# A change to a kernel

A Trainium2 kernel in raw Bass. Each change is traced through the code before it is run; then its result is given, and at the end why.

## The inputs

The reference program's inputs, by name, type and shape:

~~~text
x: float32 [8, 256, 128]
ctx_1024: float32 [8, 256, 128]
L0_attn_W_dkv: float32 [128, 32]
L0_attn_W_uk: float32 [32, 512]
L0_attn_W_uv: float32 [32, 512]
L0_attn_W_dq: float32 [128, 64]
L0_attn_W_uq: float32 [64, 512]
L0_attn_W_qr: float32 [64, 256]
L0_attn_W_kr: float32 [128, 32]
L0_attn_W_out: float32 [512, 128]
L0_attn_idx_wq: float32 [128, 256]
L0_attn_idx_wk: float32 [128, 64]
L0_attn_idx_w: float32 [4]
L0_attn_raw_delta: float32 [16]
L0_ffn_gate_w: float32 [8, 128]
L0_ffn_w1: float32 [8, 128, 512]
L0_ffn_b1: float32 [8, 512]
L0_ffn_w2: float32 [8, 512, 128]
L0_ffn_b2: float32 [8, 128]
~~~

## The kernel

This version passes the check below. Parts that the changes do not touch are left out, as marked.

~~~python
from contextlib import ExitStack
import numpy as np
import concourse.bass as bass
from concourse import mybir
from concourse.mybir import EngineType
ALU = mybir.AluOpType
ACT = mybir.ActivationFunctionType
F32 = mybir.dt.float32
BF16 = mybir.dt.bfloat16
U32 = mybir.dt.uint32
F32R = mybir.dt.float32r
I32 = mybir.dt.int32
AX = mybir.AxisListType.X
NB, L, DM = 8, 256, 128
NH, CKV, DR, DH, CQ = 8, 32, 32, 64, 64
WIN, FAR = 64, 32
NIH = 4
RH, RD = 16, 8
NE, FF = 8, 512
TQ = 16
NT = L // TQ
T0 = WIN // TQ
SLOTS = TQ * FAR
SW = 96 + 4 * FAR
SCALE = (DH + DR) ** -0.5
# ... lines 26 to 53 left out
def plan():
    at, free = {}, [(step, s) for step in range(2, NB) for s in TILE_SLOTS] + [(NB, s) for s in END_SLOTS]
# ... lines 56 to 61 left out
    gather, first, second, third = {}, {}, {}, {}
# ... lines 63 to 72 left out
def constants():
# ... lines 74 to 77 left out
    def cut(t, n):
# ... lines 79 to 88 left out
    two = lambda a, b: np.stack([a, b], 3).reshape(128, -1)
# ... lines 90 to 101 left out
    scale = base[None, None, :] ** (t[..., None] / 512.0)
# ... lines 103 to 128 left out
class Sig:
    def __init__(self, sem, per, lead=0):
        self.sem, self.per, self.lead = sem, per, lead
    def at(self, n, k):
        return (n + self.lead) * self.per + k
class Own:
    def __init__(self, eng, sig):
        self.eng, self.sig, self.n, self.k = eng, sig, 0, 0
    def batch(self, s, n):
        self.n = n
        if s < 0:
            assert self.k in (0, self.sig.per), (self.sig.sem.name, self.k, self.sig.per)
            self.k = 0
    def did(self, ins):
        ins.then_inc(self.sig.sem, 1)
        self.k += 1
        return self.k
    def wait(self, k):
        self.eng.wait_ge(self.sig.sem, self.sig.at(self.n, k))
# ... lines 148 to 153 left out
        self.first, self.last = (isinstance(n, int) and n == k for k in (0, NB - 1))
# ... lines 155 to 158 left out
C_BY = "".join(by for _, by in C_USES)
def build(nc, io, out):
    ctx = ExitStack()
    with ctx:
        sb = lambda name, shape, dt=F32: ctx.enter_context(nc.sbuf_tensor(name, shape, dt))
        pb = lambda name: ctx.enter_context(nc.psum_tensor(name, [128, 512], F32))
        def sig(name, per, lead=0):
            return Sig(ctx.enter_context(nc.semaphore(name)), per, lead)
        con = constants()
        cat, parts = {}, []
        at = 0
# ... lines 170 to 180 left out
        C = lambda name, rows=128: cst[0:rows, cat[name][0]:cat[name][1]]
# ... lines 182 to 192 left out
        idxw = sb("idxw", [128, NIH])
# ... lines 194 to 206 left out
        ra, rb = sb("ra", [128, NIH, 128]), sb("rb", [64, NIH, 192])
        sa, sbb = sb("sa", [128, 128]), sb("sbb", [64, 192])
# ... lines 209 to 213 left out
        g1, g2 = sb("g1", [128, 256]), sb("g2", [128, 256])
# ... lines 215 to 225 left out
        rot_t = g1[:, 0:192]
# ... lines 227 to 229 left out
        nmx, lsum, rls = sb("nmx", [128, 2]), sb("lsum", [128, 2]), sb("rls", [128, 2])
        pp = sb("pp", [128, 2, SW])
        ppn = sb("ppn", [128, 2, SW])
# ... lines 233 to 251 left out
        before, ones = sb("before", [128, 128], BF16), sb("ones", [128, 128], BF16)
# ... lines 253 to 267 left out
        bG, bS = pb("bG"), pb("bS")
# ... lines 269 to 284 left out
        s_prep = sig("s_prep", 14)
        s_rot, s_sin, s_dl = (sig(n, 1) for n in ("s_rot", "s_sin", "s_dl"))
        s_zero = sig("s_zero", 1)
        s_pass = sig("s_pass", 0)
        a_full = sig("a_full", 15, 2)
        a_free = sig("a_free", 15, 2)
        own_aa = sig("own_aa", 6, 1)
        a_soft = sig("a_soft", 3, 1)
        own_va = sig("own_va", 10, 1)
        own_vq, v_q = sig("own_vq", 8), sig("v_q", 1)
        top_a, top_b = sig("top_a", 11, 1), sig("top_b", 11, 1)
        a_slot = sig("a_slot", 2, 1)
        own_ga = sig("own_ga", 24, 1)
        g_kv, g_q = sig("g_kv", 1, 1), sig("g_q", 2, 1)
        g_spl, g_top = sig("g_spl", 5, 1), sig("g_top", 1, 1)
        o_ready = sig("o_ready", 6, 2)
        g_full = sig("g_full", 12, 2)
        g_out = sig("g_out", 12, 1)
        s_full = sig("s_full", 16, 1)
        s_max = sig("s_max", 16, 1)
        s_exp = sig("s_exp", 16, 1)
        s_rec = sig("s_rec", 16, 1)
        s_nrm = sig("s_nrm", 16, 1)
# ... lines 308 to 311 left out
        c_freeV = sig("c_freeV", C_BY.count("V"), 1)
        r_ks, r_qs = sig("r_ks", 2, 1), sig("r_qs", 2, 1)
        r_k, r_q = sig("r_k", 1, 1), sig("r_q", 1, 1)
        ln_st, ln_rs, ln_root = (sig(n, 2, 1) for n in ("ln_st", "ln_rs", "ln_root"))
        own_vc = sig("own_vc", 14, 1)
# ... lines 317 to 345 left out
        def flip_bank(g, k):
            return (bS, bM)[tile_no(g, k) % 2][:, 0:128] if alone(g, k - 2) else bR[:, 128:256]
        def second_bank(g, k):
            return bW[tile_no(g, k) % 2] if alone(g, k) else bR
        def program(stage_a, stage_b, stage_c, stage_d, tile_list, fetch, tile, collect, summed, means, normed, dense_first, dense_second, dense_end):
# ... lines 351 to 370 left out
            for step in range(-2, NB + 1):
                def batch(k):
                    n = step + k
                    return Inst(n, n % 2, n // 2) if 0 <= n < NB else None
                for s in range(NS):
# ... lines 376 to 381 left out
                    def part(q):
# ... lines 383 to 432 left out
        def _(sp):
            for s_ in d_put + d_out:
                sp.sem_inc(s_.sem, s_.per * s_.lead)
            def load(group, count, pairs):
                for dst, src in pairs:
                    sp.dma_start(dst, src).then_inc(group.sem, 16)
                assert 16 * len(pairs) == count
            at_ = cat["ident"]
            raw = io["raw_delta"].rearrange("(o n) -> o n", o=1)
# ... lines 442 to 461 left out
            def stage_a(s, i):
# ... lines 463 to 466 left out
                if s == 13:
                    row = slots_dram[i.par]
                    put = row[0:128 * FAR].rearrange("(p j) -> p j", j=FAR)
                    sp.wait_ge(a_slot.sem, a_slot.at(i.n, 2))
# ... lines 471 to 473 left out
                if s == 17:
                    row = slots_dram[i.par]
                    sp.wait_ge(d_put[i.par].sem, d_put[i.par].at(i.half, 32))
                    sp.wait_ge(o_ready.sem, o_ready.at(i.n - 1, 6))
                    sp.dma_start(sidx[:, :], row.rearrange("(o n) -> o n", o=1).broadcast_to([128, (L - WIN) * FAR])).then_inc(d_idx[i.par].sem, 16)
                if s == 17:
                    sp.wait_ge(a_free.sem, a_free.at(i.n, 10))
# ... lines 481 to 483 left out
            def stage_b(s, i):
# ... lines 485 to 488 left out
                if s == int(s) + 0.25 and T0 <= int(s) + 1 < NT:
                    g = int(s) + 1 - T0
                    sp.wait_ge(g_out.sem, g_out.at(i.n, g + 1))
# ... lines 492 to 571 left out
            for s_ in d_out:
                sp.wait_ge(s_.sem, s_.at(NB // 2 - 1, 16))
        @block.gpsimd
        def _(pool):
            for s_ in (own_ga, g_kv, g_q, g_spl, own_gc, r_k, r_q, r_v):
                pool.sem_inc(s_.sem, s_.per * s_.lead)
            nc.gpsimd.memset(kdn[:, :, 32:96], 0.0).then_inc(s_zero.sem, 1)
            nc.gpsimd.memset(cnm[:, :, :, :], 0.0).then_inc(s_zero.sem, 1)
            nc.gpsimd.memset(high[:, :], 0xFFFFF000).then_inc(s_zero.sem, 1)
            nc.gpsimd.memset(zt, 0.0).then_inc(s_zero.sem, 1)
            pool.wait_ge(s_zero.sem, 4)
            pool.wait_ge(s_rot.sem, 1)
            TT = nc.gpsimd.tensor_tensor
            oa = Own(pool, own_ga)
            oc = Own(pool, own_gc)
            hv = lambda ap: ap.rearrange("p (h a d) -> p h a d", a=2, d=16)
            def stage_a(s, i):
                oa.batch(s, i.n)
                if s == 6:
                    pool.wait_ge(a_soft.sem, a_soft.at(i.n, 3))
                    pool.wait_ge(a_full.sem, a_full.at(i.n - 1, 11))
                    pool.wait_ge(g_spl.sem, g_spl.at(i.n - 1, 5))
                    a = oa.did(TT(ktab[:, :, 32:64], kr[:, :, :], ka[:, :, :], ALU.add))
                    b = oa.did(TT(ktab[:, :, 64:80], kr[:, :, 16:32], ka[:, :, 16:32], ALU.add))
                    b = oa.did(TT(ktab[:, :, 80:96], kr[:, :, 0:16], ka[:, :, 0:16], ALU.add))
                    c = oa.did(nc.gpsimd.tensor_copy(kdn[:, :, 0:32], ktab[:, :, 0:32]))
# ... lines 598 to 601 left out
                    TT(kdn[:, :, 96:128], kg1[:, :, :], kg2[:, :, :], ALU.add).then_inc(g_kv.sem, 1)
                if s in (7, 9):
                    t = (s - 7) // 2
                    if i.first and t == 1:
# ... lines 606 to 608 left out
                        pool.sem_inc(own_ga.sem, 9)
                        oa.k += 9
                        pool.sem_inc(g_q.sem, 1)
# ... lines 612 to 614 left out
                    a = oa.did(TT(pr[:, t, :], pr[:, t, :], pa[:, t, :], ALU.add))
# ... lines 616 to 618 left out
                    for kind in range(2):
# ... lines 620 to 623 left out
                        a = oa.did(TT(hv(g1[:, :]), n4, c4, ALU.mult))
                        for h in range(2):
                            b = oa.did(TT(hv(g2[:, :])[:, :, h, :], n4[:, :, 1 - h, :], s4[:, :, h, :], ALU.mult))
                        oa.wait(b)
                        u, v = (g[:, :].rearrange("p (h d) -> p h d", d=32) for g in (g1, g2))
                        if kind == 0:
                            oa.did(TT(qn[:, t, :, 32:64], u, v, ALU.add))
                            oa.did(TT(qn[:, t, :, 64:96], u, v, ALU.add))
                        else:
                            TT(qn[:, t, :, 96:128], u, v, ALU.add).then_inc(g_q.sem, 1)
                if s == 11:
# ... lines 635 to 637 left out
                    pool.wait_ge(g_top.sem, g_top.at(i.n, 1))
                    TT(krest[:, :], table, ktop[:, :], ALU.subtract).then_inc(g_spl.sem, 1)
                    pool.wait_ge(g_spl.sem, g_spl.at(i.n, 1))
                    two = lambda ap: ap.rearrange("p (t c) -> p t c", t=2)
# ... lines 642 to 644 left out
                    nc.gpsimd.tensor_copy(kstk[0:64, i.par, :, :], two(ktop[0:64, :])).then_inc(g_spl.sem, 1)
                    pool.wait_ge(g_spl.sem, g_spl.at(i.n, 4))
                    nc.gpsimd.tensor_copy(kstk[64:128, i.par, :, :], two(krest[0:64, :])).then_inc(g_spl.sem, 1)
# ... lines 648 to 650 left out
            def rotate(dst, src, cos, sin, t1, t2, done):
                cs, sn = (C(n).rearrange("p (t c) -> p t c", t=2) for n in (cos, sin))
                pairs = lambda ap: ap.rearrange("p t (c e) -> p t c e", e=2)
                oc.did(TT(t1[:, :, :], src, cs, ALU.mult))
                oc_last = None
                TT(pairs(t2[:, :, :])[:, :, :, 0], pairs(src)[:, :, :, 1], pairs(sn)[:, :, :, 0], ALU.mult)
                oc_last = oc.did(TT(pairs(t2[:, :, :])[:, :, :, 1], pairs(src)[:, :, :, 0], pairs(sn)[:, :, :, 1], ALU.mult))
                oc.wait(oc_last)
                TT(dst, t1[:, :, :], t2[:, :, :], ALU.add).then_inc(done.sem, 1)
            def stage_c(s, i):
                oc.batch(-1 if s < FIRST_C else 0, i.n)
# ... lines 662 to 666 left out
                if s == 0:
                    pool.wait_ge(c_av.sem, c_av.at(i.n - 1, 2))
                    pool.sem_inc(s_pass.sem, 1)
# ... lines 670 to 708 left out
            def summed(n):
# ... lines 710 to 717 left out
                os_.wait(os_.did(TT(a, rows[:, 0, :, :], rows[:, 1, :, :], ALU.add)))
                TT(a, a, x2[:, n, :, :], ALU.add).then_inc(f_sum.sem, 1)
# ... lines 720 to 736 left out
        def _(pe):
            for s_ in (a_full, g_full, s_full, m_full, c_full, c_av, r_full):
                pe.sem_inc(s_.sem, s_.per * s_.lead)
# ... lines 740 to 752 left out
            flip(bS[:, 128:136], gate[:, :], NE).then_inc(w_full.sem, 1)
# ... lines 754 to 785 left out
            def stage_a(s, i):
                p = i.par
                def bank(u):
                    if u >= 2:
                        pe.wait_ge(a_free.sem, a_free.at(i.n, u - 1))
                    else:
                        pe.wait_ge(a_free.sem, a_free.at(i.n - 1, 14 + u))
                    return bW[(u + p) % 2]
                full = lambda ins: ins.then_inc(a_full.sem, 1)
                if s == 0:
# ... lines 796 to 800 left out
                    if i.first:
                        absorb()
                if s == 1:
                    w = bank(1)
                    if i.first:
                        pe.wait_ge(d_late.sem, LATE)
                    pe.wait_ge(a_free.sem, a_free.at(i.n, 1))
# ... lines 808 to 811 left out
                if s == 1.5:
                    w = bank(2)
                    full(MM(w[:, 0:192], iwk[:, :], xT[:, 0:192], start=True, stop=True))
                    if i.first:
                        query_weights()
                if s == 3:
                    pe.wait_ge(a_free.sem, a_free.at(i.n, 3))
# ... lines 819 to 835 left out
                if s in (5, 5.5):
                    if i.first:
# ... lines 838 to 841 left out
                if s == 6:
# ... lines 843 to 846 left out
                    if i.first:
# ... lines 848 to 862 left out
            def gather(i, tile):
                p, g = i.par, tile - T0
                if tile % 2 == 0:
                    pe.wait_ge(o_ready.sem, o_ready.at(i.n, g // 2 + 1))
                if g == 0:
                    pe.wait_ge(g_spl.sem, g_spl.at(i.n, 5))
                pe.wait_ge(g_out.sem, g_out.at(i.n, g))
# ... lines 870 to 873 left out
                else:
                    products = [(kspl[:, p, part, :], 0) for part in range(2)]
                if pair >= 4:
                    products.append((kstk[:, p, 1, :], 1))
                for n, (table, kt) in enumerate(products):
                    last = MM(w[0:96, :], table, oh[:, pair % 2, kt, SLOTS * (tile % 2):SLOTS * (tile % 2) + SLOTS],
                              start=(n == 0), stop=(n == len(products) - 1))
                last.then_inc(g_full.sem, 1)
            def scores(i, tile):
                p, g = i.par, tile - T0
                if tile == 0 or tile > T0:
                    pe.wait_ge(s_max.sem, s_max.at(i.n, tile))
                else:
                    pe.wait_ge(s_exp.sem, s_exp.at(i.n, tile))
                o = 0
                q = qall[:, p, 128 * tile:128 * tile + 128]
                if tile < T0:
                    MM(bS[:, o:o + 96], q, kd[:, p, 0:96], start=True, stop=True).then_inc(s_full.sem, 1)
                    return
                k0 = 32 * ((tile - T0) // 2)
                MM(bS[:, o:o + 96], q, kd[:, p, k0:k0 + 96], start=True, stop=True, skip_group_check=True)
                pe.wait_ge(g_out.sem, g_out.at(i.n, g + 1))
                for c in range(4):
                    last = MM(bS[32 * c:32 * c + 32, o + 96:o + SW], qall[0:96, p, 128 * tile + 32 * c:128 * tile + 32 * c + 32],
                              gs[:, g % 2, 128 * c:128 * c + 128], start=True, stop=True, skip_group_check=True)
                last.then_inc(s_full.sem, 1)
            def far_latents(i, tile):
                g = tile - T0
                pe.wait_ge(d_lat[g % 2].sem, d_lat[g % 2].at(i.n, 16 * (g // 2 + 1)))
                flip(bM[:, LATENT:LATENT + 128], vstk[:, g % 2, :], 128)
            def turn(i, tile):
                pe.wait_ge(s_nrm.sem, s_nrm.at(i.n, tile + 1))
                w = ppn[:, tile % 2, :]
                if tile < T0:
                    return flip(bM[0:96, 0:128], w[:, 0:96], 128)
                flip(bM[:, 0:128], w[:, 0:128], 128)
                return flip(bM[:, 128:256], w[:, 96:SW], 128)
            def weigh(i, tile):
                g, p = tile - T0, i.par
# ... lines 913 to 924 left out
            def stage_b(s, i):
                if s < 0:
                    return
                if s == 0:
                    pe.wait_ge(a_free.sem, a_free.at(i.n, 15))
                if s == int(s):
                    if s < NT:
                        scores(i, s)
                    if T0 <= s + 1 < NT:
# ... lines 934 to 938 left out
                if 1 <= s <= NT + 1:
                    pe.wait_ge(m_out.sem, m_out.at(i.n, s - 1))
                    pe.sem_inc(s_pass.sem, 1)
# ... lines 942 to 945 left out
                    if T0 < s <= NT:
# ... lines 947 to 950 left out
            def stage_c(s, i):
                p = i.par
                def emptied(use, n=i.n):
                    u = C_AT[use]
                    f = c_freeA if C_BY[u] == "A" else c_freeV
# ... lines 956 to 969 left out
                if s in (-2, -1.5):
# ... lines 971 to 974 left out
                    pe.wait_ge(r_ks.sem, r_ks.at(i.n, 2))
# ... lines 976 to 1000 left out
                if s in (4.5, 9):
                    t = s // 9
                    w = bank(f"queries{int(t)}")
                    pe.wait_ge(r_qs.sem, r_qs.at(i.n, 2))
# ... lines 1005 to 1024 left out
            def stage_d(s, i):
# ... lines 1026 to 1032 left out
                if s == 2 and i.n in DENSE:
                    pe.sem_inc(r_full.sem, 1)
# ... lines 1035 to 1055 left out
            def first(g, k):
# ... lines 1057 to 1135 left out
        def _(act):
            for s_ in (a_free, a_soft, own_aa, s_exp, m_out, c_freeA, c_ret, ln_rs, own_ac, r_ex, own_ad, f_rs):
                act.sem_inc(s_.sem, s_.per * s_.lead)
            AC = nc.scalar.activation
            copy = nc.scalar.copy
            act.wait_ge(d_delta.sem, DELTA)
            AC(dl[:, 1, :], dl[:, 0, :], ACT.Exp, scale=-1.0).then_inc(s_sin.sem, 1)
            act.wait_ge(s_dl.sem, 1)
            AC(dl[:, 4, :], dl[:, 2, :], ACT.Sin).then_inc(s_sin.sem, 1)
            AC(dl[:, 5, :], dl[:, 3, :], ACT.Sin).then_inc(s_sin.sem, 1)
            nc.scalar.preload_act_table_set("natural_log_exp_and_others")
            def empty(k, pairs):
                act.wait_ge(w_full.sem, k)
                for dst, src in pairs:
                    last = copy(dst, src)
# ... lines 1151 to 1153 left out
            empty(3, [(wdqT[:, :], bS[0:CQ, 0:128]), (gateT[:, :], bS[:, 128:136])])
            def absorbed():
                act.wait_ge(w_full.sem, 4)
                heads = absq[:, :].rearrange("q (c j n) -> q j c n", j=2, n=CKV)
                for j in range(2):
                    last = AC(heads[:, j, :, :], (bM, bC)[j][0:CQ, 0:128].rearrange("q (c n) -> q c n", c=4), ACT.Copy,
                              scale=SCALE)
                last.then_inc(w_free.sem, 1)
            oa = Own(act, own_aa)
            oc = Own(act, own_ac)
            def stage_a(s, i):
                p = i.par
                full = lambda u: act.wait_ge(a_full.sem, a_full.at(i.n, u + 1))
                free = lambda ins: ins.then_inc(a_free.sem, 1)
                ring = lambda u: bW[(u + p) % 2]
                oa.batch(s, i.n)
                if s == 0:
                    full(0)
                    free(copy(xT[:, :], ring(0)[:, 0:256]))
                    if i.first:
# ... lines 1174 to 1177 left out
                if s == 1.5:
                    full(2)
                    free(copy(kiT[:, :], ring(2)[:, 0:192]))
                    if i.first:
                        empty(5, [(wq_all[:, :], bG[:, :])])
                if s == 3:
                    for r in range(2):
                        full(3 + r)
                        if r == 0:
                            act.wait_ge(own_va.sem, own_va.at(i.n, 0))
                        free(AC(ra[:, r::2, :], ring(3 + r)[:, 0:256].rearrange("p (c n) -> p c n", c=2), ACT.Relu))
                if s == 4.5:
                    for r in range(2):
                        full(5 + r)
                        free(AC(rb[:, r::2, :], ring(5 + r)[0:64, 0:384].rearrange("p (c n) -> p c n", c=2), ACT.Relu))
                if s in (5, 5.5):
                    for t in [int(2 * s) - 10]:
                        full(7 + t)
# ... lines 1196 to 1199 left out
                        k = oa.did(AC(pa[:, t, :], w[:, 256:512], ACT.Abs))
                        free(AC(pr[:, t, :], w[:, 256:512], ACT.Relu))
                        oa.wait(k)
                        k = oa.did(AC(pa[:, t, :], pa[:, t, :], ACT.Exp, scale=-1.0))
                        oa.wait(k)
                        AC(pa[:, t, :], pa[:, t, :], ACT.Ln, bias=1.0).then_inc(a_soft.sem, 1)
                if s == 6:
# ... lines 1207 to 1210 left out
                    if not i.first:
                        act.wait_ge(d_ck.sem, d_ck.at(i.n - 1, 16 * len(WINDOWS)))
                    copy(ktab[:, :, 0:32], kv[:, :, 0:32])
                    k = oa.did(AC(ka[:, :, :], kv[:, :, 32:64], ACT.Abs))
                    free(AC(kr[:, :, :], kv[:, :, 32:64], ACT.Relu))
                    oa.wait(k)
                    k = oa.did(AC(ka[:, :, :], ka[:, :, :], ACT.Exp, scale=-1.0))
                    oa.wait(k)
                    AC(ka[:, :, :], ka[:, :, :], ACT.Ln, bias=1.0).then_inc(a_soft.sem, 1)
                if s == 7 and i.first:
# ... lines 1221 to 1223 left out
                if s == 9:
                    full(10)
                    copy(kd[:, p, :], ring(10)[:, 0:256]).then_inc(a_free.sem, 1)
                if s in (12, 12.5, 14, 14.5):
                    t = (int(s) - 12) // 2
                    for hg in [int(2 * s) % 2]:
                        u = 11 + 2 * t + hg
                        full(u)
                        dst = qall[:, p, 1024 * t:1024 * t + 1024].rearrange("p (t h) -> p h t", h=NH)[:, 4 * hg:4 * hg + 4, :]
                        free(copy(dst, ring(u)[:, :].rearrange("p (h t) -> p h t", h=4)))
            def stage_b(s, i):
                p = i.par
                if s < 0:
                    return
                if s == int(s):
                    if s < NT:
                        act.wait_ge(s_max.sem, s_max.at(i.n, s + 1))
                        act.wait_ge(s_nrm.sem, s_nrm.at(i.n, s - 1))
                        w = 96 if s < T0 else SW
                        AC(pp[:, s % 2, 0:w], bS[:, 0:w] if s < T0 else pp[:, s % 2, :], ACT.Exp, scale=1.0 if s < T0 else -1.0,
                           bias=nmx[:, s % 2:s % 2 + 1], accum_out=lsum[:, s % 2:s % 2 + 1]).then_inc(s_exp.sem, 1)
                    return
                if s > int(s) + 0.25:
                    return
                s = int(s)
                if 1 <= s <= NT + 1:
                    act.wait_ge(m_full.sem, m_full.at(i.n, s))
                    if s <= T0:
# ... lines 1252 to 1254 left out
                    if T0 < s <= NT:
# ... lines 1256 to 1263 left out
            def rsqrt_start(i, k):
                act.wait_ge(ln_st.sem, ln_st.at(i.n, k))
                m = oc.did(AC(lnv[:, 1, :], lnv[:, 0, :], ACT.Ln))
                oc.wait(m)
                AC(lnv[:, 2, :], lnv[:, 1, :], ACT.Exp, scale=-0.5).then_inc(ln_rs.sem, 1)
            def stage_c(s, i):
                full = lambda use: act.wait_ge(c_full.sem, c_full.at(i.n, C_AT[use] + 1))
                free = lambda ins: ins.then_inc(c_freeA.sem, 1)
                oc.batch(-1 if s < FIRST_C else 0, i.n)
# ... lines 1273 to 1286 left out
                if s in (4.5, 9):
                    full("queries0" if s == 4.5 else "queries1")
                    for v in range(4):
                        last = AC(qV[:, :, v, :], bC[:, :].rearrange("p (g c) -> p g c", g=4), ACT.Copy,
                                  scale=C("variant")[:, v:v + 1])
# ... lines 1292 to 1298 left out
            od = Own(act, own_ad)
            def stage_d(s, i):
                if s == 0:
                    act.wait_ge(r_lg.sem, r_lg.at(i.n, 1))
                    AC(ex[:, :, :], lg[:, :, :], ACT.Exp).then_inc(r_ex.sem, 1)
# ... lines 1304 to 1307 left out
            def tile(g, k, q):
                if q == (0 if alone(g, k) else 1) and 0 <= k + 1 < GROUPS[g][1]:
# ... lines 1310 to 1314 left out
                    for f in range(4):
                        last = AC(ht[:, t % 2, f, :], w[:, 128 * f:128 * f + 128], ACT.Relu,
# ... lines 1317 to 1322 left out
            def means(n):
                act.wait_ge(f_st.sem, f_st.at(n, 1))
                od.batch(-1, n)
                od.wait(od.did(AC(fln[:, 1, :], fln[:, 0, :], ACT.Ln)))
                AC(fln[:, 2, :], fln[:, 1, :], ACT.Exp, scale=-0.5).then_inc(f_rs.sem, 1)
            def normed(n):
                pass
            def dense_first(v):
# ... lines 1331 to 1333 left out
                for half in range(2):
                    act.wait_ge(e_first.sem, e_first.at(v, half + 1))
                    w = (bH, bG)[half]
                    for f in range(2):
                        b = FF + 2 * half + f
                        last = AC(hs[:, v % 2, 2 * half + f, :], w[:, 256 * f:256 * f + 256], ACT.Relu, bias=wt[:, t % NW, b:b + 1])
                    last.then_inc(e_h.sem, 1)
            def dense_second(v):
                pass
            def dense_end(d):
                means(DENSE[d])
            program(stage_a, stage_b, stage_c, stage_d, tile_list, fetch, tile, collect, summed, means, normed, dense_first, dense_second, dense_end)
            assert oa.k == own_aa.per and oc.k == own_ac.per, (oa.k, oc.k)
        @block.vector
        def _(dve):
            for s_ in (own_va, g_top, r_ks, r_qs, top_a, top_b, a_slot, o_ready, g_out, s_max, s_rec, s_nrm, c_freeV, ln_st, own_vc,
                       c_x1, c_x2, r_lg, r_m, r_place, own_vd, own_vf, f_st, ln_root):
                dve.sem_inc(s_.sem, s_.per * s_.lead)
            TT, TS, STT = nc.vector.tensor_tensor, nc.vector.tensor_scalar, nc.vector.scalar_tensor_tensor
            prep = Own(dve, s_prep)
            def link(ins):
                prep.wait(prep.did(ins))
            dve.wait_ge(s_zero.sem, 4)
            nc.vector.memset(rank_t[0:32, :], 1.0)
            dve.wait_ge(s_sin.sem, 1)
            link(TS(dl[:, 2, :], dl[:, 1, :], 1.0, None, ALU.add))
            link(nc.vector.reciprocal(dl[:, 1, :], dl[:, 2, :]))
            link(TS(dl[:, 2, :], dl[:, 1, :], -2 * np.pi, np.pi, ALU.mult, ALU.add))
# ... lines 1362 to 1365 left out
            link(TS(dl[:, 0, :], dl[:, 1, :], -2.0, 1.0, ALU.mult, ALU.add))
# ... lines 1367 to 1372 left out
            link(TT(rc, wide(C("cos2")), cd, ALU.mult))
            link(TT(rt, wide(C("sin2")), sd, ALU.mult))
            link(TT(rc, rc, rt, ALU.subtract))
            link(TT(rs, wide(C("ssin2")), cd, ALU.mult))
            link(TT(rt, wide(C("scos2")), sd, ALU.mult))
            TT(rs, rs, rt, ALU.add).then_inc(s_rot.sem, 1)
            dve.wait_ge(s_rot.sem, 1)
            dve.wait_ge(d_late.sem, LATE)
            def ranks():
                for lo in (32, 64):
                    r = slice(lo, lo + 32)
                    link(TS(rank_u[r, :], C("rank_a")[r, :], dl[r, 0, 16:17], None, ALU.mult))
                    last = STT(rank_t[r, :], C("rank_b")[r, :], dl[r, 1, 16:17], rank_u[r, :], ALU.mult, ALU.add)
# ... lines 1386 to 1388 left out
                nc.vector.tensor_copy(before[:, :], C("before"))
                dve.wait_ge(s_rot.sem, 2)
                assert prep.k == s_prep.per, prep.k
            def second_half():
                oq = Own(dve, own_vq)
                hv = lambda ap: ap.rearrange("p (h a d) -> p h a d", a=2, d=16)
                dve.wait_ge(a_soft.sem, a_soft.at(0, 2))
                oq.wait(oq.did(TT(pr[:, 1, :], pr[:, 1, :], pa[:, 1, :], ALU.add)))
                n4 = hv(pr[:, 1, :])
                one, two = (r[:, :, :].rearrange("p t d -> p (t d)") for r in (r1, r2))
                u, v = (r.rearrange("p (h d) -> p h d", d=32) for r in (one, two))
                for kind in range(2):
# ... lines 1401 to 1404 left out
                    oq.did(TT(hv(one), n4, c4, ALU.mult))
                    for h in range(2):
                        k = oq.did(TT(hv(two)[:, :, h, :], n4[:, :, 1 - h, :], s4[:, :, h, :], ALU.mult))
                    oq.wait(k)
                    if kind == 0:
                        oq.did(TT(qn[:, 1, :, 32:64], u, v, ALU.add))
                        oq.did(TT(qn[:, 1, :, 64:96], u, v, ALU.add))
                    else:
                        TT(qn[:, 1, :, 96:128], u, v, ALU.add).then_inc(v_q.sem, 1)
            def top_keys(i):
                dve.wait_ge(g_kv.sem, g_kv.at(i.n, 1))
                dve.wait_ge(g_spl.sem, g_spl.at(i.n - 1, 5))
                TT(ktop[:, :].bitcast(U32), ktab[:, :, :].rearrange("p t c -> p (t c)").bitcast(U32), high[:, 0:1].broadcast_to([128, 192]),
                   ALU.bitwise_and).then_inc(g_top.sem, 1)
            ov, oc = Own(dve, own_va), Own(dve, own_vc)
            def settled():
                dve.sem_inc(s_pass.sem, 1)
            flat = lambda ap: ap.rearrange("p t c -> p (t c)")
            twice = lambda x: x[:, :, :].rearrange("p t (g o d) -> p (t g) o d", g=4, o=1).broadcast_to([128, 8, 2, 32])
            def split(top, rest, x, done, first):
                mask = high[:, 0:1].rearrange("p (a b c) -> p a b c", a=1, b=1) if len(x.shape) == 4 else high[:, 0:1]
                TT(top.bitcast(U32), x.bitcast(U32), mask.broadcast_to(list(x.shape)), ALU.bitwise_and).then_inc(done.sem, 1)
                dve.wait_ge(done.sem, first)
                TT(rest, x, top, ALU.subtract).then_inc(done.sem, 1)
            def weighted(raw, dst, cut, n):
                k = ov.did(TS(dst, raw[:, 0, :], idxw[0:n, 0:1], None, ALU.mult))
                for h in range(1, NIH):
                    ov.wait(k)
                    k = ov.did(STT(dst, raw[:, h, :], idxw[0:n, h:h + 1], dst, ALU.mult, ALU.add))
                ov.wait(k)
                ov.did(TT(dst, dst, cut, ALU.min))
            def top(i, k, sig_, s_, v, idx):
                r, what = k // 3, k % 3
                if k == 0:
                    dve.wait_ge(own_va.sem, own_va.at(i.n, 5 if sig_ is top_a else 10))
                else:
                    dve.wait_ge(sig_.sem, sig_.at(i.n, k))
                settled()
                v8_, i8_ = v[:, 8 * r:8 * r + 8], idx[:, 8 * r:8 * r + 8]
                if what == 0:
                    ins = nc.vector.max(v8_, s_)
                elif what == 1:
                    ins = nc.vector.max_index(i8_, v8_, s_)
                else:
                    ins = nc.vector.match_replace(s_, v8_, s_, TAKEN)
                ins.then_inc(sig_.sem, 1)
            def stage_a(s, i):
                ov.batch(s, i.n)
                if s == 4:
                    dve.wait_ge(a_free.sem, a_free.at(i.n, 5))
                    weighted(ra, sa[:, :], C("cut_a"), 128)
                if s == 5:
                    dve.wait_ge(a_free.sem, a_free.at(i.n, 7))
                    weighted(rb, sbb[:, :], C("cut_b", 64), 64)
                if s == 9 and not i.first:
                    top_keys(i)
                for d in range(2) if s == int(s) else ():
                    ka_, kb_ = 2 * (s - 5) + d, 2 * (s - 6) + d
                    if 0 <= ka_ < 11:
                        top(i, ka_, top_a, sa[:, :], va, ia)
                    if 0 <= kb_ < 11:
                        top(i, kb_, top_b, sbb[:, :], vb, ib)
                if s == 12:
                    dve.wait_ge(d_put[1 - i.par].sem, d_put[1 - i.par].at(i.half - 1 + i.par, 32))
                    dve.wait_ge(top_a.sem, top_a.at(i.n, 11))
                    nc.vector.tensor_copy(ja[:, :], ia[:, :]).then_inc(a_slot.sem, 1)
                    dve.wait_ge(top_b.sem, top_b.at(i.n, 11))
                    nc.vector.tensor_copy(jb[:, :], ib[:, :]).then_inc(a_slot.sem, 1)
                    if i.first:
# ... lines 1474 to 1476 left out
            def stage_b(s, i):
# ... lines 1478 to 1480 left out
                if s in (1.25, 3.25, 5.25, 7.25, 9.25, 11.25):
# ... lines 1482 to 1488 left out
                    last = TS(oh[:, c % 2, 0, :], src, C("key_no")[:, keys:keys + 1], None, ALU.is_equal)
                    if c >= 4:
                        last = TS(oh[:, c % 2, 1, :], src, C("key_no")[:, 2:3], None, ALU.is_equal)
                    last.then_inc(o_ready.sem, 1)
                    return
                if s == int(s) + 0.75 and s < NT:
                    t = int(s)
                    w = 96 if t < T0 else SW
                    dve.wait_ge(s_exp.sem, s_exp.at(i.n, t + 1))
                    nc.vector.reciprocal(rls[:, t % 2:t % 2 + 1], lsum[:, t % 2:t % 2 + 1]).then_inc(s_rec.sem, 1)
                    dve.wait_ge(m_full.sem, m_full.at(i.n, max(0, t - 1)))
                    dve.wait_ge(s_rec.sem, s_rec.at(i.n, t + 1))
                    TS(ppn[:, t % 2, 0:w], pp[:, t % 2, 0:w], rls[:, t % 2:t % 2 + 1], None,
                       ALU.mult).then_inc(s_nrm.sem, 1)
                if s != int(s):
                    return
                if s < NT:
                    dve.wait_ge(s_full.sem, s_full.at(i.n, s + 1))
                    if s < T0:
                        nc.vector.tensor_reduce(nmx[:, s % 2:s % 2 + 1], bS[:, 0:96], AX, ALU.max,
                                                negate=True).then_inc(s_max.sem, 1)
                    else:
                        dve.wait_ge(s_nrm.sem, s_nrm.at(i.n, s - 1))
                        nc.vector.tensor_tensor_reduce(pp[:, s % 2, :], bS[:, 0:SW], C(f"hide{s % 2}"), -1.0, 3e38, ALU.add, ALU.min,
                                                       accum_out=nmx[:, s % 2:s % 2 + 1]).then_inc(s_max.sem, 1)
                if T0 <= s + 1 < NT:
                    g = s + 1 - T0
                    if g >= 2:
                        dve.wait_ge(d_lat[g % 2].sem, d_lat[g % 2].at(i.n, 16 * (g // 2)))
                    dve.wait_ge(g_full.sem, g_full.at(i.n, g + 1))
                    TT(gs[:, g % 2, :].rearrange("p (t j) -> p t j", j=FAR),
                       bG[0:96, :].rearrange("p (t j) -> p t j", j=FAR),
                       rank_t[:, :].rearrange("p (o j) -> p o j", o=1).broadcast_to([96, TQ, FAR]),
                       ALU.mult).then_inc(g_out.sem, 1)
            def moments(own, y, stats, m, ln, done):
# ... lines 1524 to 1530 left out
                TS(ln[:, 0, :], m[:, :, 1], EPS, None, ALU.add).then_inc(done.sem, 1)
            def root(own, ln, done):
                own.wait(own.did(STT(ln[:, 3, :], ln[:, 2, :], -0.5, ln[:, 0, :], ALU.mult, ALU.mult)))
                own.wait(own.did(TT(ln[:, 4, :], ln[:, 3, :], ln[:, 2, :], ALU.mult)))
                STT(ln[:, 5, :], ln[:, 4, :], 1.5, ln[:, 2, :], ALU.add, ALU.mult).then_inc(done.sem, 1)
# ... lines 1536 to 1540 left out
            def stage_c(s, i):
                p = i.par
                full = lambda use: dve.wait_ge(c_full.sem, c_full.at(i.n, C_AT[use] + 1))
                free = lambda ins: ins.then_inc(c_freeV.sem, 1)
                freed = lambda use: dve.wait_ge(c_freeV.sem, c_freeV.at(i.n, C_BY[:C_AT[use] + 1].count("V")))
                two = lambda ap: ap.rearrange("p (t c) -> p t c", t=2)
                oc.batch(-1 if s < FIRST_C else 0, i.n)
                if s == -2.5:
# ... lines 1549 to 1551 left out
                    split(parts[:, :, 0, :, :], parts[:, :, 1, :, :], twice(rkn), r_ks, r_ks.at(i.n, 1))
                if s == 0:
                    full("out")
                    dve.wait_ge(d_cx[p].sem, d_cx[p].at(i.half, 32))
                    free(TT(y[:, :, :], two(bC[:, 0:256]), xr[:, p, :, :], ALU.add))
                    freed("out")
                    moments(oc, y, bst, mv, lnv, ln_st)
                if s == 3:
# ... lines 1560 to 1562 left out
                    split(parts[:, :, 0, :, :], parts[:, :, 1, :, :], twice(rqn), r_qs, r_qs.at(i.n, 1))
                if s == 1:
                    dve.wait_ge(ln_rs.sem, ln_rs.at(i.n, 1))
                    normalise(oc, i, 1, x1, y, mv, lnv, c_x1)
                if s == -1:
                    full("state")
                    free(TT(st[:, :], bC[:, 0:128], C("carry"), ALU.mult))
                if s in SCORES_AT:
# ... lines 1571 to 1573 left out
                    free(TT(sm[:, u % 4, :].rearrange("p (v c) -> p v c", v=4), bC[:, :].rearrange("p (v c) -> p v c", v=4),
                            C("causal").rearrange("p (o c) -> p o c", o=1).broadcast_to([128, 4, 128]), ALU.mult))
                if s == 14.5:
                    full("retained")
                    dve.wait_ge(c_x1.sem, c_x1.at(i.n, 1))
                    free(TT(y[:, :, :], two(bC[:, 0:256]), x1[:, :, :], ALU.add))
                    freed("retained")
                    moments(oc, y, bst, mv, lnv, ln_st)
                if s == 15.5:
                    dve.wait_ge(ln_rs.sem, ln_rs.at(i.n, 2))
                    normalise(oc, i, 2, x2[:, i.n, :, :], y, mv, lnv, c_x2)
            od, of = Own(dve, own_vd), Own(dve, own_vf)
            def over_experts(r):
                return mx2[:, r, :].rearrange("p (t o) -> p t o", o=1).broadcast_to([128, 2, NE])
            def router(i):
                dve.wait_ge(r_ex.sem, r_ex.at(i.n, 1))
                k = od.did(nc.vector.tensor_reduce(mx2[:, 1, :], ex[:, :, :], AX, ALU.add))
# ... lines 1591 to 1605 left out
                if i.n in DENSE:
                    gates(i, k)
                    dve.sem_inc(own_vd.sem, own_vd.per - od.k)
# ... lines 1609 to 1614 left out
                TT(hot[:, :, :], hm[:, i.par, 0, :, :], hm[:, i.par, 1, :, :], ALU.add).then_inc(r_m.sem, 1)
# ... lines 1616 to 1628 left out
            def stage_d(s, i):
# ... lines 1630 to 1638 left out
                if s == 3 and i.n not in DENSE:
# ... lines 1640 to 1644 left out
                    TT(taken[:, :], bR[:, 32:40], since, ALU.add).then_inc(r_place.sem, 1)
            ol, os_ = Own(dve, own_vl), Own(dve, own_vs)
            def tile_list(g):
# ... lines 1648 to 1660 left out
                for b in batches:
                    os_.batch(-1, b)
                    base = row0[:, :].rearrange("p (o e) -> p o e", o=1).broadcast_to([128, 2, NE])
                    k = os_.did(TT(place[:, b % 2, :, :], place[:, b % 2, :, :], base, ALU.add))
# ... lines 1665 to 1669 left out
                    k = os_.did(nc.vector.tensor_reduce(qs[:, :], qq[:, :, :], AX, ALU.add))
# ... lines 1671 to 1674 left out
                k = ol.did(TT(past[:, :, :], ends_row.broadcast_to([1, MOST, NE]),
                              C("tile_row", 1).rearrange("p (t e) -> p t e", e=NE), ALU.is_le))
                ol.wait(k)
                k = ol.did(nc.vector.tensor_reduce(owner[:, :], past[:, :, :], AX, ALU.add))
# ... lines 1679 to 1682 left out
            def tile(g, k, q):
# ... lines 1684 to 1690 left out
                if q == 1 and 0 <= k < n:
# ... lines 1692 to 1695 left out
                    TT(ot[:, t % NO, :], second_bank(g, k)[:, 0:128], wt[:, t % NW, B2_AT:], ALU.add).then_inc(t_out.sem, 1)
# ... lines 1697 to 1705 left out
            def summed_rows(n, rows):
                of.batch(-1, n)
# ... lines 1708 to 1711 left out
            def dense_first(v):
# ... lines 1713 to 1716 left out
                for r in range(2):
                    before_ = x2[:, DENSE[d], r, :] if e == 0 else accd[d][:, r, :]
                    k = oe.did(STT(accd[d][:, r, :], wt[:, t % NW, B2_AT:], gg[:, d, r, e:e + 1], before_, ALU.mult, ALU.add))
                oe.wait(k)
            def dense_second(v):
                d, e = v // NE, v % NE
                dve.wait_ge(e_second.sem, e_second.at(v, 1))
                for r in range(2):
                    k = oe.did(STT(accd[d][:, r, :], bW[v % 2][:, 128 * r:128 * r + 128], gg[:, d, r, e:e + 1], accd[d][:, r, :],
                                   ALU.mult, ALU.add))
                oe.wait(k)
                dve.sem_inc(e_out.sem, 1)
            def dense_end(d):
# ... lines 1730 to 1733 left out
                    dve.wait_ge(e_ln.sem, e_ln.at(d - 1, 2))
                summed_rows(n, accd[d])
                dve.wait_ge(f_rs.sem, f_rs.at(n, 1))
                root(of, fln, f_root)
                dve.wait_ge(f_root.sem, f_root.at(n, 1))
                for r in range(2):
                    TS(accd[d][:, r, :], accd[d][:, r, :], fmv[:, r, 0:1], fln[:, 5, r:r + 1], ALU.subtract, ALU.mult).then_inc(e_ln.sem, 1)
            program(stage_a, stage_b, stage_c, stage_d, tile_list, fetch, tile, collect, summed, means, normed, dense_first, dense_second, dense_end)
            assert ov.k == own_va.per and oc.k == own_vc.per, (ov.k, oc.k)
WEIGHTS, OUT_WEIGHTS, DELTA, LATE, TABLES = 16 * 6, 16 * 2, 16 * 2, 16 * 5, 16 * 2
CLEARED = 16 * sum((n + 3) // 4 for _, n in GROUPS)
_INS = ["x", "ctx_1024"] + ["L0_attn_" + n for n in (
    "W_dkv", "W_uk", "W_uv", "W_dq", "W_uq", "W_qr", "W_kr", "W_out", "idx_wq", "idx_wk", "idx_w", "raw_delta",
)] + ["L0_ffn_gate_w"]
def kernel(**inputs):
    import concourse.bacc as bacc
# ... lines 1750 to 1752 left out
    for name in _INS:
# ... lines 1754 to 1756 left out
        io[short] = nc.dram_tensor("in_" + name, a.shape, mybir.dt.from_np(a.dtype), kind="ExternalInput").ap()
# ... lines 1758 to 1763 left out
    io["experts"] = nc.dram_tensor("in_experts", packed.shape, F32, kind="ExternalInput").ap()
# ... lines 1765 to 1768 left out
~~~

## The check

Each version is built for the chip and then run in the instruction-level simulator with its race detector on. The run must end, and the outputs must be finite and agree with the reference within bounds. A version can fail by a data race, a semaphore race, a deadlock, NaN or inf, wrong values, a read of memory that it has not written, or a refusal by the build. The simulator fills memory that was never written with NaN and refuses most reads of bytes that still belong to an earlier tile.

## Change 1, to the kernel above

~~~diff
--- before.py
+++ after.py
@@ -881,11 +881,11 @@
                 last.then_inc(g_full.sem, 1)
             def scores(i, tile):
                 p, g = i.par, tile - T0
-                if tile == 0 or tile > T0:
-                    pe.wait_ge(s_max.sem, s_max.at(i.n, tile))
+                if 2 <= tile < T0 + 2:
+                    pe.wait_ge(s_exp.sem, s_exp.at(i.n, tile - 1))
                 else:
-                    pe.wait_ge(s_exp.sem, s_exp.at(i.n, tile))
-                o = 0
+                    pe.wait_ge(s_max.sem, s_max.at(i.n, tile - 1))
+                o = 256 * (tile % 2)
                 q = qall[:, p, 128 * tile:128 * tile + 128]
                 if tile < T0:
                     MM(bS[:, o:o + 96], q, kd[:, p, 0:96], start=True, stop=True).then_inc(s_full.sem, 1)
@@ -1240,7 +1240,7 @@
                         act.wait_ge(s_max.sem, s_max.at(i.n, s + 1))
                         act.wait_ge(s_nrm.sem, s_nrm.at(i.n, s - 1))
                         w = 96 if s < T0 else SW
-                        AC(pp[:, s % 2, 0:w], bS[:, 0:w] if s < T0 else pp[:, s % 2, :], ACT.Exp, scale=1.0 if s < T0 else -1.0,
+                        AC(pp[:, s % 2, 0:w], bS[:, 256 * (s % 2):256 * (s % 2) + w] if s < T0 else pp[:, s % 2, :], ACT.Exp, scale=1.0 if s < T0 else -1.0,
                            bias=nmx[:, s % 2:s % 2 + 1], accum_out=lsum[:, s % 2:s % 2 + 1]).then_inc(s_exp.sem, 1)
                     return
                 if s > int(s) + 0.25:
@@ -1505,11 +1505,11 @@
                 if s < NT:
                     dve.wait_ge(s_full.sem, s_full.at(i.n, s + 1))
                     if s < T0:
-                        nc.vector.tensor_reduce(nmx[:, s % 2:s % 2 + 1], bS[:, 0:96], AX, ALU.max,
+                        nc.vector.tensor_reduce(nmx[:, s % 2:s % 2 + 1], bS[:, 256 * (s % 2):256 * (s % 2) + 96], AX, ALU.max,
                                                 negate=True).then_inc(s_max.sem, 1)
                     else:
                         dve.wait_ge(s_nrm.sem, s_nrm.at(i.n, s - 1))
-                        nc.vector.tensor_tensor_reduce(pp[:, s % 2, :], bS[:, 0:SW], C(f"hide{s % 2}"), -1.0, 3e38, ALU.add, ALU.min,
+                        nc.vector.tensor_tensor_reduce(pp[:, s % 2, :], bS[:, 256 * (s % 2):256 * (s % 2) + SW], C(f"hide{s % 2}"), -1.0, 3e38, ALU.add, ALU.min,
                                                        accum_out=nmx[:, s % 2:s % 2 + 1]).then_inc(s_max.sem, 1)
                 if T0 <= s + 1 < NT:
                     g = s + 1 - T0
~~~

### Trace

1. The diff, hunk by hunk.
   - `scores` (PE): the slot wait changes. Tiles 2 to 5 wait `s_exp` at `tile - 1`; all others wait `s_max` at `tile - 1`. The offset `o` becomes `256 * (tile % 2)` in bank `bS`.
   - `stage_b` on ACT: for `s < T0`, Exp reads `bS` at column `256 * (s % 2)`.
   - `stage_b` on DVE: `tensor_reduce` (s < 4) and `tensor_tensor_reduce` (s >= 4) read `bS` at `256 * (s % 2)`.
   - No semaphore gains or loses an increment, and no buffer is added.

2. Sizes. `SW = 96 + 4 * 32 = 224`. The odd slot ends at column 256 + 224 = 480, and `pb` gives 512 fp32 columns, which is one 2 KiB bank. The access is in bounds, and both slots lie in the same bank over the same 128 partitions. Operand kinds are unchanged: PE writes PSUM, and ACT and DVE read it, each with one PSUM tensor input.

3. Do the readers use the half that PE wrote? PE uses `tile % 2`, while DVE and ACT use `s % 2` with `s = tile`. Tile 0 uses columns 0:96, tile 3 uses 256:352, tile 4 uses 0:224 and tile 15 uses 256:480. For tile >= 4, columns `o:o+96` come from the first MM, and `o+96:o+224` from the four MMs on partitions 0, 32, 64 and 96. Everything read is written first, and `s_full` is incremented by the last MM. This closes both the stale-data and the unwritten-memory questions.

4. Does `start=True` on one half damage the other? It clears written bits over the bank, not data, and each product in `scores` is a single MM that overwrites. Nothing accumulates in `bS` within this function, so the values survive.

5. Is each half's previous occupant gone before it is overwritten?
   - `s_max` and `s_exp` have per = 16 and lead 1. At n = 0, tile 0 waits `s_max` 16 - 1 = 15, already met by the lead of 16.
   - For n > 0, tile 0 waits for tile 14 of the previous batch, also half 0. Tile 1 waits `s_max.at(n, 0)`, tile 15 of the previous batch, half 1.
   - Tile 2 waits `s_exp.at(n, 1)`, the Exp of tile 0, which is the last reader of half 0. Tile 5 waits `s_exp.at(n, 4)`, the Exp of tile 3.
   - Tile 6 waits `s_max.at(n, 5)`, the max of tile 4. That is enough because Exp for tile 4 reads `pp`. Tile 15 waits for the max of tile 13.
   
   By address, no overwrite precedes its last reader.

6. Can the new waits hang? Each threshold is reached one tile earlier than the old one: tile 1 formerly needed `s_exp.at(n, 1)` and now needs `s_max.at(n, 0)`. The waits are weaker, the increments are the same, and no cycle is added. Each semaphore still has the same single producing engine, so no new ambiguous wait appears.

7. May PE write one half while another engine reads the other? The halves are disjoint by address, but the Trainium skill's PSUM page makes the collision unit the bank with the 32-partition quadrant. Two engines in the same bank and quadrant raise an error even at disjoint columns; hardware does not arbitrate. So MM(tile) must also be ordered against the readers of tile - 1.
   - The old code did this: tile 1 waited for the Exp of tile 0, and tile 6 waited for the max of tile 5.
   - New tile 1 waits only on the previous batch. DVE starts `tensor_reduce` on `bS[:, 0:96]` once `s_full.at(n, 1)` arrives, and ACT then runs Exp on it. PE's `MM(bS[:, 256:352], ...)` needs neither of them.
   - New tile 2 waits for the Exp of tile 0, while the max and Exp of tile 1 may be reading columns 256:352.
   - New tile 6 waits for the max of tile 4. DVE may still be in `tensor_tensor_reduce` on `bS[:, 256:480]` for tile 5.

8. Does some other PE wait supply the missing order? Candidates in the printed lines:
   - In `scores`, `g_out.at(i.n, g + 1)` is produced by DVE's multiply in step tile - 1, issued after the max of tile - 1. It stands after the first MM into `bS[:, o:o+96]`, so that MM is already out. It does not exist for tiles 1 to 3.
   - `gather` for tile waits `g_out.at(i.n, g)`, whose multiply was issued in DVE step tile - 2, after the max of tile - 2 only. That is one tile short.
   - `turn(tile)` waits `s_nrm.at(i.n, tile + 1)`, a completion that follows Exp and the max. Its call is in left-out lines. The normalisation of tile - 1 is issued by DVE at step tile - 1 + 0.75. ACT's `m_full.at(i.n, s)` for the same product is taken at step s, beside the scores of tile s, so the turn of tile - 1 is placed around step tile, where `scores` is printed first in the slot.
   - `m_out.at(i.n, s - 1)` at step s likewise comes after `scores(i, s)` and concerns earlier tiles.
   - Stages A, C and D put other PE waits between two steps, partly left out. They may delay PE by chance, but the printed ones name no max or Exp of the current `bS` tile.
   
   No printed line closes the question.

9. The batch boundary has the same hole. Tile 0 of batch n writes half 0 after the max of tile 14 of batch n - 1, while the max of tile 15 reads 256:480. The `a_free.at(i.n, 15)` wait at s == 0 concerns `qall` copies on ACT, not that DVE read. `flip_bank` also uses `bS[:, 0:128]` late in the run; its ordering with tile 15 is in left-out lines and is not needed for the finding.

10. Weighing. Data placement, bounds, slot reuse and liveness hold by address. What fails is the bank rule: a PE write to `bS` is unordered with DVE (and, for tiles 0 to 3, ACT) reading the other half of the same bank in all four quadrants. It is likely open from tile 1 of the first batch and recurs through the batches. The forecast is a PSUM bank conflict reported as a race, before any wrong value shows. The remaining doubt is whether waits in left-out PE code happen to separate the accesses.

Verdict before the run: it fails with a data race (chance of passing: 17 in 100).

### Result

The version failed with a data race.

~~~text
PsumBankConflict: PSUM bank conflict (core 0): DVE READ(bS) and the earlier PE WRITE(bS) both use PSUM bank 1, partitions 0-31, and nothing orders them: the earlier instruction is PE instruction #80 and engine DVE is only synchronized with PE instructions through #78.
Prior Instruction I-2466 :  PE Matmult wait:S[s_exp]>=17 out=[dt.float32@bS_set:[[512, 128], [1, 96]]] in=[dt.float32@kd_set:[[512, 128], [1, 96]], dt.float32@qall_set+256:[[4096, 128], [1, 128]]] start_tensor_calc=True stop_tensor_calc=True tile_size=(128, 128) tile_position=(0, 0)  update:S[s_full]++1
Current Instruction I-10905 : DVE TensorReduce wait:S[s_full]>=18 out=[dt.float32@nmx_set+1:[[2, 128], [1, 1]]] in=[dt.float32@bS_set+256:[[512, 128], [1, 96]]] op=AluOpType.max axis=AxisListType.X negate=True  update:S[s_max]++1
~~~

## Why change 1 failed

Another version passed the same check. Against the failing version (the hunks that bear on the fault; 7 others are left out):

~~~diff
--- before.py
+++ after.py
@@ -881,11 +901,11 @@
                 last.then_inc(g_full.sem, 1)
             def scores(i, tile):
                 p, g = i.par, tile - T0
-                if 2 <= tile < T0 + 2:
-                    pe.wait_ge(s_exp.sem, s_exp.at(i.n, tile - 1))
+                if tile == 0 or tile > T0:
+                    pe.wait_ge(s_max.sem, s_max.at(i.n, tile))
                 else:
-                    pe.wait_ge(s_max.sem, s_max.at(i.n, tile - 1))
-                o = 256 * (tile % 2)
+                    pe.wait_ge(s_exp.sem, s_exp.at(i.n, tile))
+                o = 0
                 q = qall[:, p, 128 * tile:128 * tile + 128]
                 if tile < T0:
                     MM(bS[:, o:o + 96], q, kd[:, p, 0:96], start=True, stop=True).then_inc(s_full.sem, 1)
@@ -1240,7 +1260,7 @@
                         act.wait_ge(s_max.sem, s_max.at(i.n, s + 1))
                         act.wait_ge(s_nrm.sem, s_nrm.at(i.n, s - 1))
                         w = 96 if s < T0 else SW
-                        AC(pp[:, s % 2, 0:w], bS[:, 256 * (s % 2):256 * (s % 2) + w] if s < T0 else pp[:, s % 2, :], ACT.Exp, scale=1.0 if s < T0 else -1.0,
+                        AC(pp[:, s % 2, 0:w], bS[:, 0:w] if s < T0 else pp[:, s % 2, :], ACT.Exp, scale=1.0 if s < T0 else -1.0,
                            bias=nmx[:, s % 2:s % 2 + 1], accum_out=lsum[:, s % 2:s % 2 + 1]).then_inc(s_exp.sem, 1)
                     return
                 if s > int(s) + 0.25:
@@ -1505,11 +1528,11 @@
                 if s < NT:
                     dve.wait_ge(s_full.sem, s_full.at(i.n, s + 1))
                     if s < T0:
-                        nc.vector.tensor_reduce(nmx[:, s % 2:s % 2 + 1], bS[:, 256 * (s % 2):256 * (s % 2) + 96], AX, ALU.max,
+                        nc.vector.tensor_reduce(nmx[:, s % 2:s % 2 + 1], bS[:, 0:96], AX, ALU.max,
                                                 negate=True).then_inc(s_max.sem, 1)
                     else:
                         dve.wait_ge(s_nrm.sem, s_nrm.at(i.n, s - 1))
-                        nc.vector.tensor_tensor_reduce(pp[:, s % 2, :], bS[:, 256 * (s % 2):256 * (s % 2) + SW], C(f"hide{s % 2}"), -1.0, 3e38, ALU.add, ALU.min,
+                        nc.vector.tensor_tensor_reduce(pp[:, s % 2, :], bS[:, 0:SW], C(f"hide{s % 2}"), -1.0, 3e38, ALU.add, ALU.min,
                                                        accum_out=nmx[:, s % 2:s % 2 + 1]).then_inc(s_max.sem, 1)
                 if T0 <= s + 1 < NT:
                     g = s + 1 - T0
~~~

The deciding rule is on the Trainium skill's PSUM page and in the message: two engines collide by bank and 32-partition quadrant, whatever the columns. Two halves of `bS` are still one bank.

The named matmul waits `s_exp>=17`. With per 16 and lead 1, that is `s_exp.at(0, 1)`, so it is tile 2 of batch 0, writing columns 0:96. The named `TensorReduce` waits `s_full>=18` and reads `bS_set+256`, so it is the maximum of tile 1. It needs only tile 1's scores, and the message says DVE is synchronized with PE only through #78, while the write is #80.

In the other direction, `pe.wait_ge(s_exp.sem, s_exp.at(i.n, tile - 1))` covers the Exp of tile 0 and says nothing of tile 1's reader. PE's write and DVE's read are therefore unordered in one bank.

The repair restores `s_exp.at(i.n, tile)` for tiles 1 to 4 and `s_max.at(i.n, tile)` otherwise, with `o = 0`, and returns both readers to column 0. Tile 2 again waits 18, the Exp of tile 1, which itself waits for that tile's maximum. That is a cure.

A chip is exposed too: the same page measured TensorE writes against VectorE reads at disjoint columns raising `PSUM_COLLISION`, with mostly wrong data for the reader, when the accesses overlap.

The trace in hindsight. Step 7 decided it, and its line "New tile 2 waits for the Exp of tile 0, while the max and Exp of tile 1 may be reading columns 256:352" is the reported pair. Recounted: tile 0 of batch 0 waits `s_max` 15, tile 2 waits `s_exp` 17, and the odd slot ends at column 480.

Step 8's placing of `turn` rested on left-out lines. The result shows that nothing there orders the tile 2 write with the tile 1 maximum. Step 10's "open from tile 1 of the first batch" is wrong: in the left-out schedule PE waits `a_free.at(1, 1)` before `scores` of tile 1 in batch 0, and ACT raises it on a copy issued after the Exp of tile 0, which itself waits for that tile's maximum. The tile 6 pair and step 9's batch boundary were not run to a report. Step 9 is also doubtful: PE's own `turn` of tile 15 waits `s_nrm.at(i.n, 16)`, which follows the maximum of tile 15, so that hole is already closed if the left-out schedule puts this `turn` before slot 0 of the next batch. The passing version again waits for the preceding tile's last reader in each of these places.

To carry over. When a PSUM bank is split into halves so that a matmul can run one tile ahead, check that its wait still covers every other engine's read of the other half. Disjoint columns do not separate engines within one bank and quadrant.
